# Reordering the conv attention's projected rows to query, value, key, with the bias column loaded separately

A Trainium2 kernel in raw Bass, reviewed for correctness before it was run.

## The reference

~~~python
import numpy as np
import jax
import jax.numpy as jnp
def _softmax(x, axis=-1):
    return jax.nn.softmax(x, axis=axis)
def _gelu(x):
    return jax.nn.gelu(x, approximate=True)
def _silu(x):
    return jax.nn.silu(x)
def _sigmoid(x):
    return jax.nn.sigmoid(x)
def _layernorm(x, axis=-1, eps=1e-05):
    m = jnp.mean(x, axis=axis, keepdims=True)
    v = jnp.var(x, axis=axis, keepdims=True)
    return (x - m) / jnp.sqrt(v + eps)
def _scatter_add(tgt, idx, src, axis=0):
    return tgt.at[idx].add(src)
def _segment_sum(src, seg, n):
    return jax.ops.segment_sum(src, seg, n)
kernel_name = 'mk_conv_attn_hybrid_d2_conv_nchw512_r2_37b21f'
def setup_inputs(seed: int=0):
    np.random.seed(seed)
    _w = jnp.asarray
    def _rec_inputs():
        import jax
        import jax.numpy as jnp
        _gk = jax.random.key(seed)
        x = -0.000125 + 0.9999 * jax.random.normal(jax.random.fold_in(_gk, 1), (16, 256, 32, 32), jnp.float32)
        return x
    x = _rec_inputs()
    def _L0_conv_setup():
        import jax, jax.numpy as jnp
        import numpy as np
        def conv1x1(x, W, b):
            return jnp.einsum('bchw,oc->bohw', x, W) + b[None, :, None, None]
        key = jax.random.key(seed)
        ks = jax.random.split(key, 10)
        B, C, H, W = (16, 256, 32, 32)
        c = C // 8
        s_in = 1.0 / np.sqrt(C)
        s_c = 1.0 / np.sqrt(c)
        return {'x': jax.random.normal(ks[0], (B, C, H, W), dtype=jnp.float32), 'Wq': jax.random.normal(ks[1], (c, C), dtype=jnp.float32) * s_in, 'bq': jax.random.normal(ks[2], (c,), dtype=jnp.float32) * 0.01, 'Wk': jax.random.normal(ks[3], (c, C), dtype=jnp.float32) * s_in, 'bk': jax.random.normal(ks[4], (c,), dtype=jnp.float32) * 0.01, 'Wv': jax.random.normal(ks[5], (c, C), dtype=jnp.float32) * s_in, 'bv': jax.random.normal(ks[6], (c,), dtype=jnp.float32) * 0.01, 'Wo': jax.random.normal(ks[7], (C, c), dtype=jnp.float32) * s_c, 'bo': jax.random.normal(ks[8], (C,), dtype=jnp.float32) * 0.01, 'gamma': jax.random.uniform(ks[9], (1,), dtype=jnp.float32)}
    _L0_conv_all = _L0_conv_setup()
    _L0_conv_in = {k: v for k, v in _L0_conv_all.items() if k in ('Wq', 'bq', 'Wk', 'bk', 'Wv', 'bv', 'Wo', 'bo', 'gamma')}
    del _L0_conv_all
    def _L1_attn_setup():
        import jax, jax.numpy as jnp
        import numpy as np
        B, S, D = (2, 1024, 256)
        H = 8
        G = 4
        LAMBDA_INIT = 0.2
        EPS = 1e-05
        key = jax.random.key(seed)
        ks = jax.random.split(key, 16)
        n = jax.random.normal
        return {'x': n(ks[0], (B, S, D), jnp.float32), 'K1_w': n(ks[1], (D, D), jnp.float32) * 0.02, 'K1_b': n(ks[2], (D,), jnp.float32) * 0.02, 'Q1_w': n(ks[3], (D, D), jnp.float32) * 0.02, 'K2_w': n(ks[4], (D, D), jnp.float32) * 0.02, 'K2_b': n(ks[5], (D,), jnp.float32) * 0.02, 'Q2_w': n(ks[6], (D, D), jnp.float32) * 0.02, 'V_w': n(ks[7], (D, D), jnp.float32) * 0.02, 'lambda_q1': n(ks[8], (H, 1), jnp.float32), 'lambda_k1': n(ks[9], (H, 1), jnp.float32), 'lambda_q2': n(ks[10], (H, 1), jnp.float32), 'lambda_k2': n(ks[11], (H, 1), jnp.float32), 'gn_w': jnp.ones((D,), jnp.float32), 'gn_b': jnp.zeros((D,), jnp.float32), 'out_w': n(ks[12], (D, D), jnp.float32) * 0.02, 'out_b': n(ks[13], (D,), jnp.float32) * 0.02}
    _L1_attn_all = _L1_attn_setup()
    _L1_attn_in = {k: v for k, v in _L1_attn_all.items() if k in ('K1_w', 'K1_b', 'Q1_w', 'K2_w', 'K2_b', 'Q2_w', 'V_w', 'lambda_q1', 'lambda_k1', 'lambda_q2', 'lambda_k2', 'gn_w', 'gn_b', 'out_w', 'out_b')}
    del _L1_attn_all
    def _L1_ffn_setup():
        import jax, jax.numpy as jnp
        import numpy as np
        B, T, D = (4, 512, 256)
        E, TOP_K, H = (8, 2, 128)
        key = jax.random.key(seed)
        ks = jax.random.split(key, 8)
        s = 0.02
        return {'x': jax.random.normal(ks[0], (B, T, D), dtype=jnp.float32), 'router': jax.random.normal(ks[1], (D, E), dtype=jnp.float32) * s, 'shared_gate': jax.random.normal(ks[2], (D, H), dtype=jnp.float32) * s, 'shared_up': jax.random.normal(ks[3], (D, H), dtype=jnp.float32) * s, 'shared_down': jax.random.normal(ks[4], (H, D), dtype=jnp.float32) * s, 'W_gate': jax.random.normal(ks[5], (E, D, H), dtype=jnp.float32) * s, 'W_up': jax.random.normal(ks[6], (E, D, H), dtype=jnp.float32) * s, 'W_down': jax.random.normal(ks[7], (E, H, D), dtype=jnp.float32) * s}
    _L1_ffn_all = _L1_ffn_setup()
    _L1_ffn_in = {k: v for k, v in _L1_ffn_all.items() if k in ('router', 'shared_gate', 'shared_up', 'shared_down', 'W_gate', 'W_up', 'W_down')}
    del _L1_ffn_all
    return {'x': x, 'L0_conv_Wq': _L0_conv_in['Wq'], 'L0_conv_bq': _L0_conv_in['bq'], 'L0_conv_Wk': _L0_conv_in['Wk'], 'L0_conv_bk': _L0_conv_in['bk'], 'L0_conv_Wv': _L0_conv_in['Wv'], 'L0_conv_bv': _L0_conv_in['bv'], 'L0_conv_Wo': _L0_conv_in['Wo'], 'L0_conv_bo': _L0_conv_in['bo'], 'L0_conv_gamma': _L0_conv_in['gamma'], 'L1_attn_K1_w': _L1_attn_in['K1_w'], 'L1_attn_K1_b': _L1_attn_in['K1_b'], 'L1_attn_Q1_w': _L1_attn_in['Q1_w'], 'L1_attn_K2_w': _L1_attn_in['K2_w'], 'L1_attn_K2_b': _L1_attn_in['K2_b'], 'L1_attn_Q2_w': _L1_attn_in['Q2_w'], 'L1_attn_V_w': _L1_attn_in['V_w'], 'L1_attn_lambda_q1': _L1_attn_in['lambda_q1'], 'L1_attn_lambda_k1': _L1_attn_in['lambda_k1'], 'L1_attn_lambda_q2': _L1_attn_in['lambda_q2'], 'L1_attn_lambda_k2': _L1_attn_in['lambda_k2'], 'L1_attn_gn_w': _L1_attn_in['gn_w'], 'L1_attn_gn_b': _L1_attn_in['gn_b'], 'L1_attn_out_w': _L1_attn_in['out_w'], 'L1_attn_out_b': _L1_attn_in['out_b'], 'L1_ffn_router': _L1_ffn_in['router'], 'L1_ffn_shared_gate': _L1_ffn_in['shared_gate'], 'L1_ffn_shared_up': _L1_ffn_in['shared_up'], 'L1_ffn_shared_down': _L1_ffn_in['shared_down'], 'L1_ffn_W_gate': _L1_ffn_in['W_gate'], 'L1_ffn_W_up': _L1_ffn_in['W_up'], 'L1_ffn_W_down': _L1_ffn_in['W_down']}
def reference(x, L0_conv_Wq, L0_conv_bq, L0_conv_Wk, L0_conv_bk, L0_conv_Wv, L0_conv_bv, L0_conv_Wo, L0_conv_bo, L0_conv_gamma, L1_attn_K1_w, L1_attn_K1_b, L1_attn_Q1_w, L1_attn_K2_w, L1_attn_K2_b, L1_attn_Q2_w, L1_attn_V_w, L1_attn_lambda_q1, L1_attn_lambda_k1, L1_attn_lambda_q2, L1_attn_lambda_k2, L1_attn_gn_w, L1_attn_gn_b, L1_attn_out_w, L1_attn_out_b, L1_ffn_router, L1_ffn_shared_gate, L1_ffn_shared_up, L1_ffn_shared_down, L1_ffn_W_gate, L1_ffn_W_up, L1_ffn_W_down):
    import jax
    import jax.numpy as jnp
    def _L0_conv_ref(x, Wq, bq, Wk, bk, Wv, bv, Wo, bo, gamma):
        import jax, jax.numpy as jnp
        import numpy as np
        def conv1x1(x, W, b):
            return jnp.einsum('bchw,oc->bohw', x, W) + b[None, :, None, None]
        B, C, H, W = x.shape
        c = Wq.shape[0]
        N = H * W
        queries = conv1x1(x, Wq, bq).reshape(B, c, N)
        keys = conv1x1(x, Wk, bk).reshape(B, N, c)
        attn = jax.nn.softmax(jnp.einsum('bcn,bnd->bcd', queries, keys), axis=-1)
        values = conv1x1(x, Wv, bv).reshape(B, c, N)
        out = jnp.einsum('bcd,bdn->bcn', attn, values).reshape(B, c, H, W)
        out = conv1x1(out, Wo, bo)
        return out * gamma + x
    def _L1_attn_ref(x, K1_w, K1_b, Q1_w, K2_w, K2_b, Q2_w, V_w, lambda_q1, lambda_k1, lambda_q2, lambda_k2, gn_w, gn_b, out_w, out_b):
        import jax, jax.numpy as jnp
        import numpy as np
        B, S, D = (2, 1024, 256)
        H = 8
        G = 4
        LAMBDA_INIT = 0.2
        EPS = 1e-05
        b, s, d = x.shape
        hd = d // H
        def heads(t):
            return t.reshape(b, s, H, hd).transpose(0, 2, 1, 3)
        q1 = heads(x @ Q1_w.T)
        k1 = heads(x @ K1_w.T + K1_b)
        q2 = heads(x @ Q2_w.T)
        k2 = heads(x @ K2_w.T + K2_b)
        v = heads(x @ V_w.T)
        scale = hd ** 0.5
        a1 = jax.nn.softmax(jnp.einsum('bhqd,bhkd->bhqk', q1, k1) / scale, axis=-1)
        a2 = jax.nn.softmax(jnp.einsum('bhqd,bhkd->bhqk', q2, k2) / scale, axis=-1)
        lam = jnp.exp(lambda_q1 * lambda_k1) - jnp.exp(lambda_q2 * lambda_k2) + LAMBDA_INIT
        attn = a1 - lam.reshape(1, H, 1, 1) * a2
        o = jnp.einsum('bhqk,bhkd->bhqd', attn, v)
        o = o.transpose(0, 2, 1, 3).reshape(b, s, d)
        xc = o.transpose(0, 2, 1).reshape(b, G, d // G, s)
        mu = xc.mean(axis=(2, 3), keepdims=True)
        var = xc.var(axis=(2, 3), keepdims=True)
        xn = ((xc - mu) * jax.lax.rsqrt(var + EPS)).reshape(b, d, s)
        xn = xn * gn_w[None, :, None] + gn_b[None, :, None]
        y = xn.transpose(0, 2, 1) @ out_w.T + out_b
        return y
    def _L1_ffn_ref(x, router, shared_gate, shared_up, shared_down, W_gate, W_up, W_down):
        import jax, jax.numpy as jnp
        import numpy as np
        B, T, D = (4, 512, 256)
        E, TOP_K, H = (8, 2, 128)
        b, t, d = x.shape
        n = b * t
        x_flat = x.reshape(n, d)
        shared_out = jax.nn.silu(x_flat @ shared_gate) * (x_flat @ shared_up) @ shared_down
        probs = jax.nn.softmax(x_flat @ router, axis=-1)
        topk_scores, topk_idx = jax.lax.top_k(probs, TOP_K)
        combine = jnp.zeros((n, E), dtype=x.dtype)
        combine = combine.at[jnp.arange(n)[:, None], topk_idx].set(topk_scores)
        gate = jax.nn.silu(jnp.einsum('nd,edh->enh', x_flat, W_gate))
        up = jnp.einsum('nd,edh->enh', x_flat, W_up)
        y = jnp.einsum('enh,ehd->end', gate * up, W_down)
        routed_out = jnp.einsum('ne,end->nd', combine, y)
        return (shared_out + routed_out).reshape(b, t, d)
    def _gn(v, G=32, eps=1e-05):
        B_, C_, H_, W_ = v.shape
        g = v.reshape(B_, G, C_ // G, H_, W_)
        m = jnp.mean(g, axis=(2, 3, 4), keepdims=True)
        s = jnp.var(g, axis=(2, 3, 4), keepdims=True)
        return ((g - m) / jnp.sqrt(s + eps)).reshape(v.shape)
    def _ln_c(v, eps=1e-06):
        m = jnp.mean(v, axis=1, keepdims=True)
        s = jnp.var(v, axis=1, keepdims=True)
        return (v - m) / jnp.sqrt(s + eps)
    def _ln_t(v, eps=1e-05):
        m = jnp.mean(v, axis=-1, keepdims=True)
        s = jnp.var(v, axis=-1, keepdims=True)
        return (v - m) / jnp.sqrt(s + eps)
    def _to_tokens(v):
        B_, C_, H_, W_ = v.shape
        return v.reshape(B_, C_, H_ * W_).transpose(0, 2, 1)
    def _from_tokens(t, like):
        B_, C_, H_, W_ = like.shape
        return t.transpose(0, 2, 1).reshape(B_, C_, H_, W_)
    x = _L0_conv_ref(x, L0_conv_Wq, L0_conv_bq, L0_conv_Wk, L0_conv_bk, L0_conv_Wv, L0_conv_bv, L0_conv_Wo, L0_conv_bo, L0_conv_gamma)
    t = _to_tokens(x)
    t = t + _L1_attn_ref(_ln_t(t), L1_attn_K1_w, L1_attn_K1_b, L1_attn_Q1_w, L1_attn_K2_w, L1_attn_K2_b, L1_attn_Q2_w, L1_attn_V_w, L1_attn_lambda_q1, L1_attn_lambda_k1, L1_attn_lambda_q2, L1_attn_lambda_k2, L1_attn_gn_w, L1_attn_gn_b, L1_attn_out_w, L1_attn_out_b)
    t = t + _L1_ffn_ref(_ln_t(t), L1_ffn_router, L1_ffn_shared_gate, L1_ffn_shared_up, L1_ffn_shared_down, L1_ffn_W_gate, L1_ffn_W_up, L1_ffn_W_down)
    x = _from_tokens(t, x)
    return x
_drawn_inputs = setup_inputs
def setup_inputs(seed=0):
    import zlib
    import numpy as np
    out = dict(_drawn_inputs(seed))
    spreads = {'L1_attn_gn_w': (1.0, 0.2), 'L1_attn_gn_b': (0.0, 0.318)}
    factors = {'L0_conv_bq': 2.896,
     'L0_conv_bk': 8.0,
     'L1_attn_K1_b': 8.0,
     'L1_attn_K2_b': 8.0,
     'L1_attn_out_b': 3.146,
     'L1_ffn_router': 8.0,
     'L1_ffn_shared_gate': 5.525,
     'L1_ffn_shared_up': 5.416,
     'L1_ffn_shared_down': 5.456,
     'L1_ffn_W_gate': 8.0,
     'L1_ffn_W_up': 8.0,
     'L1_ffn_W_down': 8.0}
    for name, (base, spread) in spreads.items():
        noise = np.random.default_rng([zlib.crc32(name.encode()), seed]).standard_normal(out[name].shape)
        drawn = base * np.exp(spread * noise) if base else spread * noise
        out[name] = jnp.asarray(drawn.astype(out[name].dtype))
    for name, factor in factors.items():
        out[name] = (out[name] * factor).astype(out[name].dtype)
    return out
~~~

## The kernel before

This version passed the check below.

Parts that the change does not touch are left out, as marked.

~~~python
from contextlib import ExitStack
import numpy as np
import concourse.bass as bass
from concourse import mybir
F32 = mybir.dt.float32
F32R = mybir.dt.float32r
ACT = mybir.ActivationFunctionType
ALU = mybir.AluOpType
AX = mybir.AxisListType
P = 128
B, C, N = 16, 256, 1024
CT = C // P
NT = N // P
HALF = 512
NH = N // HALF
CR = 32
NR = N // P
HEADS, HD = 8, 32
UNITS = 2 * HEADS
SCALE = float(HD) ** -0.5
E, HID = 8, 128
NE = E + 1
CQ = 256
AUX = 96
KS = AUX + 2
NST, NP, NS = 3, 4, 2
PAIRS = NT // 2
GROUPS = 3
def sum_groups(u):
    return ((0, 1, 2), (3, 4, 5), (6, 7)) if u < UNITS - 1 else ((0, 1, 2), (3, 4, 5))
def alone(u):
    return () if u < UNITS - 1 else (6, 7)
ADDED = [u * NT + kt for u in range(UNITS) for group in sum_groups(u) for kt in group[1:]]
LN_EPS = 1e-5
W_QK = 0
W_V = W_QK + 4 * CT * C
W_O = W_V + CT * C
W_R = W_O + CT * C
W_GU = W_R + CT * E
W_DOWN = W_GU + NE * 2 * CT * HID
W_SEL = W_DOWN + NE * C
W_SPLIT = W_SEL + E
F_QKV = 0
F_WO = F_QKV + CT * 3 * CR
F_ID = F_WO + C
F_BLK = F_ID + P
F_IDX = F_BLK + P
F_VEC = F_IDX + NT * E
(V_BVK, V_BO, V_GAM, V_K1B, V_K2B, V_GNW, V_GNB, V_OUTB, V_LAM) = (
    0, 1, 3, 4, 6, 8, 10, 12, 14)
F_ALL = F_VEC + V_LAM + 32
def adds(tile):
    u, kt = divmod(tile, NT)
    upto = max([kt] + [group[1] for group in sum_groups(u) if kt == group[0]])
    return sum(at <= u * NT + upto for at in ADDED)
def ones_after(u, pair):
    late = {2: (u, 0), 0: (u - 1, 1), 1: (u - 1, 2)}.get(pair)
    return [late] if late and late[0] >= 0 else []
AHEAD = NT + 4
PROJ_BESIDE = ((5, 1), (5, 2), (5, 3), (6, 0))
def back_bank(i, k):
    return (0, 1, 4, 5)[k] if i else (k + 2) % 4
def ring_order():
    before = [("proj", t) for t in range(4)] + [("score", 0, q) for q in range(NT)] + [("turn", 0)]
    before += [("score", *divmod(n, NT)) for n in range(NT, AHEAD)]
    beside = {}
    for u in range(UNITS):
        for pair in range(PAIRS):
            beside[u, pair] = [("turn", u + 1)] if 2 * pair == 2 * NT - AHEAD and u + 1 < UNITS else []
# ... lines 70 to 76 left out
BEFORE, BESIDE = ring_order()
RING = BEFORE + [item for place in sorted(BESIDE) for item in BESIDE[place]]
RING_AT = {item: n for n, item in enumerate(RING)}
SLOT_USES = [len(range(s, UNITS, NST)) for s in range(NST)]
STACK_DMAS, AUX_DMAS = 5, 2
DVE_STEPS = 148
RECIP_AT, HEAD_AT = (4, 5), 6
RECIPS = len(RECIP_AT)
FIRST_STEPS = 14
NORM_AT = (UNITS - 1, 0)
def build(nc, x, w_split, w_full, out):
    ctx = ExitStack()
    with ctx:
        def sb(name, shape, dt=F32):
            return ctx.enter_context(nc.sbuf_tensor(name, shape, dt))
        def sem(name):
            return ctx.enter_context(nc.semaphore(name))
# ... lines 94 to 97 left out
        gbo = sb("gamma_bo", [P, CT])
        nlam = sb("minus_lambda", [P, HEADS])
        xin = sb("x_tile", [P, CT, N])
        res = sb("residual", [P, CT, N])
        xh = sb("act_hi", [P, CT, N], F32R)
        xl = sb("act_lo", [P, CT, N], F32R)
        stage = sb("stage", [P, 2, 4, N])
        stack = sb("stack", [P, NST, 2, N], F32R)
        probs = sb("probs", [P, NP, N])
        psums = sb("prob_sums", [P, NS, N])
        vt = sb("v_tokens", [P, NT, C])
        ocm = xin
        oh = sb("o_head", [P, 2, CQ])
        rec = sb("recip_sum", [P, CQ])
        comb_t = stack[:, NST - 1, 0, :]
        nm = sb("minus_max", [P, 2, NT])
        mrow = sb("max_rows", [NT, 2, P], F32R)
        small = sb("small", [P, 160])
        route = sb("route", [P, 6, NT * E])
        ot = route[:, 0:4, :].rearrange("p a n -> p (a n)")
        flat = stage[:, :, :, :].rearrange("p a t n -> p (a t n)")
        xt = flat[:, 0:NT * C].rearrange("p (t c) -> p t c", t=NT)
        vkq_sb = flat[0:3 * CR, 4096:4096 + N]
        vk_sb = vkq_sb[0:2 * CR, :]
        qt_sb = flat[:, 5120:5120 + NR * CR].rearrange("p (r c) -> p r c", r=NR)
        kt_sb = flat[:, 5376:5376 + NR * CR].rearrange("p (r c) -> p r c", r=NR)
        a2_sb = flat[0:CR, 5632:5632 + C]
        at_sb = flat[0:CR, 5888:5888 + 5 * CR].rearrange("p (a c) -> p a c", a=5)
        on_sb = flat[:, 0:CT * N].rearrange("p (t n) -> p t n", t=CT)
        raw_rest = probs[:, :, :].rearrange("p s n -> p (s n)")[:, 0:W_SPLIT - W_DOWN]
        th = flat[:, 0:2 * HALF].rearrange("p (s n) -> p s n", s=2)
        hid = flat[:, 1024:1024 + 2 * HALF].rearrange("p (s n) -> p s n", s=2)
        hh, hl = (stack[:, slot, 0, :].rearrange("p (s n) -> p s n", s=2) for slot in range(2))
        gu = flat[:, 2048:2048 + HALF]
        guu = flat[:, 2560:2560 + HALF]
        lrow = flat[:, 3072:3072 + N]
        last_out = flat[:, 3072:3072 + CT * HALF].rearrange("p (t n) -> p t n", t=CT)
        ps = ctx.enter_context(nc.psum_tensor("psum", [P, 8, HALF], F32))
        def wide(slot):
            return ps[:, 2 - 2 * slot:4 - 2 * slot, :]
        def ident():
            return wf[:, F_ID:F_ID + P]
        def vec(c, n=1, rows=P):
            return wf[0:rows, F_VEC + c:F_VEC + c + n]
        def conv_small(c):
# ... lines 143 to 158 left out
        proj_hi = sem("proj_hi")
        stack_in = [sem(f"stack_in{s}") for s in range(NST)]
        aux_in = [sem(f"aux_in{s}") for s in range(NST)]
        st_full, p_ready, pv_done = sem("st_filled"), sem("probs_ready"), sem("pv_done")
        sum_pool, ones_done = sem("sum_by_pool"), sem("ones_done")
        o_free, oh_ready = sem("o_free"), sem("o_head_ready")
        o_in = [sem(f"o_in{s}") for s in range(2)]
        g_stat, g_full, g_var, g_sd, g_coef = sem("gn_stat"), sem("gn_filled"), sem("gn_var"), sem("gn_sd"), sem("gn_coefficients")
        on_ready, on_hi, on_lo = sem("on_ready"), sem("on_hi"), sem("on_lo")
        y1_full, y1_ready = sem("y1_filled"), sem("y1_ready")
        r_full, r_rows, r_z, r_exp, r_comb = sem("router_filled"), sem("router_rows"), sem("router_z"), sem("router_exp"), sem("combine_ready")
        cb_full, cb_hi, cb_lo = sem("combine_filled"), sem("combine_hi"), sem("combine_lo")
        f_full, f_th, f_hid, f_hi, f_lo, f_down, f_out = (
            sem("ffn_filled"), sem("ffn_tanh"), sem("ffn_hidden"), sem("ffn_hidden_hi"), sem("ffn_hidden_lo"), sem("ffn_down"), sem("ffn_out"))
        block = ctx.enter_context(nc.Block())
        @block.sync
        def _(sp):
            sp.dma_start(wf[:, :], w_full).then_inc(full_in, 16)
            sp.dma_start(flat[:, 0:W_DOWN], w_split[:, 0:W_DOWN]).then_inc(raw_in, 16)
            sp.dma_start(raw_rest, w_split[:, W_DOWN:W_SPLIT]).then_inc(raw_in, 16)
            sp.dma_start(xin[:, :, :], x[0].rearrange("(t p) n -> p t n", p=P)).then_inc(x_in, 16)
            def load_keys(n):
                sp.wait_ge(vk_ready, n * NH + NH)
                sp.dma_start(kt_sb.rearrange("p r c -> p (r c)"), vk_sb[CR:2 * CR, :]
                             .rearrange("p (a n) -> p a n", a=4)).then_inc(kt_in, 16)
            load_keys(0)
            def batch(b, following):
                def load_stack(u):
                    s, rows, m = u % NST, slice(HD * (u // 2 % 4), HD * (u // 2 % 4) + HD), u % 2
                    st = stack[:, s, :, :].bitcast(F32)
                    q_parts = ((st[HD:2 * HD, 0, :], stage[rows, 1, 2 * m, :]),
                               (st[2 * HD:3 * HD, 0, :], stage[rows, 0, 2 * m, :]))
                    k_parts = ((st[0:HD, :, :], stage[rows, 0, 2 * m:2 * m + 2, :]),
                               (st[HD:2 * HD, 1, :], stage[rows, 0, 2 * m + 1, :]),
                               (st[2 * HD:3 * HD, 1, :], stage[rows, 1, 2 * m + 1, :]))
                    for t, parts in ((2 * m, q_parts), (2 * m + 1, k_parts)):
                        if u < 2:
                            sp.wait_ge(ring_free, b * len(RING) + RING_AT["proj", t] + 1)
                        elif u >= NST and t == 2 * m:
                            sp.wait_ge(st_full, b * 2 * UNITS * NT + (u - NST + 1) * 2 * NT)
                        for dst, src in parts:
                            sp.dma_start(dst, src).then_inc(stack_in[s], 16)
                def load_aux(u):
                    sp.wait_ge(ring_free, b * len(RING) + RING_AT["turn", u] + 1)
                    for part in range(2):
                        sp.dma_start(stack[AUX + part:AUX + part + 1, u % NST, 0, :].bitcast(F32)
                                     .rearrange("p (t n) -> p t n", t=NT),
                                     mrow[:, part, :].bitcast(F32)).then_inc(aux_in[u % NST], 16)
                def save_head(h):
                    sp.wait_ge(oh_ready, b * HEADS + h + 1)
                    for c in range(4):
                        sp.dma_start(ocm[HD * (h % 4):HD * (h % 4) + HD, h // 4, c * CQ:(c + 1) * CQ],
# ... lines 211 to 221 left out
                save_head(HEADS - 1)
                sp.wait_ge(on_lo, b * NH * CT + NH * CT)
                sp.dma_start(xin[:, :, :], x[following].rearrange("(t p) n -> p t n", p=P)).then_inc(x_in, 16)
                load_keys(b + 1)
                for half in range(NH):
                    sp.wait_ge(f_out, b * NH * CT + CT + CT * (half + 1))
                    cols = slice(half * HALF, (half + 1) * HALF)
                    sp.dma_start(out[b].rearrange("(t p) n -> p t n", p=P)[:, :, cols],
# ... lines 230 to 232 left out
            batch(B - 1, B - 1)
            sp.wait_ge(y_out[0], B * 16)
            sp.wait_ge(y_out[1], (B + 1) * 16)
        @block.gpsimd
        def _(pool):
# ... lines 238 to 247 left out
                        n = u * GROUPS + g
                        total = psums[:, n % NS, :]
                        for kt in group[1:]:
                            k = u * NT + kt
                            pool.wait_ge(p_ready, b * 2 * UNITS * NT + 2 * k + 2)
                            if kt == group[1] and n >= NS:
                                pool.wait_ge(ones_done, b * UNITS * GROUPS + n - NS + 1)
                            if kt > group[1]:
                                pool.wait_ge(sum_pool, b * len(ADDED) + adds(k) - 1)
                            first = probs[:, (k - 1) % NP, :] if kt == group[1] else total
                            nc.gpsimd.tensor_tensor(total, first, probs[:, k % NP, :], ALU.add).then_inc(sum_pool, 1)
                        if g == 0 and u % 2 and u >= 3:
                            add_head((u - 3) // 2)
        @block.scalar
        def _(act):
            act.wait_ge(raw_in, 32)
            nc.scalar.activation(wh[:, 0:W_DOWN], flat[:, 0:W_DOWN], ACT.Copy).then_inc(setup, 1)
            nc.scalar.activation(wh[:, W_DOWN:W_SPLIT], raw_rest, ACT.Copy).then_inc(setup, 1)
            act.wait_ge(full_in, 16)
            act.wait_ge(setup_step, 2)
            nc.scalar.activation(small[:, 16:32], small[:, 0:16], ACT.Exp).then_inc(setup_step, 1)
            def conv_vk(n, half):
                act.wait_ge(vk_full, n * NH + half + 1)
                nc.scalar.activation(vkq_sb[:, half * HALF:(half + 1) * HALF], ps[0:3 * CR, 2 + half, :],
                                     ACT.Identity, bias=vec(V_BVK, rows=3 * CR)).then_inc(vk_ready, 1)
            def conv_exp(n):
                act.wait_ge(a_max, n + 1)
                nc.scalar.activation(at_sb[:, 0, :], ps[0:CR, 7, C:C + CR], ACT.Exp, bias=conv_small(0),
                                     accum_out=conv_small(1)).then_inc(a_exp, 1)
            act.wait_ge(setup, 7)
            conv_vk(0, 0)
            conv_vk(0, 1)
            conv_exp(0)
            def normalise(n, i):
                act.wait_ge(t_var, n * 2 + i + 1)
                nc.scalar.activation(small[:, 64:72], small[:, 56:64], ACT.Sqrt).then_inc(t_sd, 1)
                act.wait_ge(t_rs, n * 2 + i + 1)
                for k in range(2):
                    for tt in (2 * k, 2 * k + 1):
                        last = nc.scalar.activation(
                            xt[:, tt, :], ps[:, 6 + k, (tt % 2) * C:(tt % 2 + 1) * C], ACT.Identity,
                            bias=small[:, 80 + tt:81 + tt], scale=small[:, 72 + tt:73 + tt])
                    last.then_inc(n_act, 1)
            normalise(0, 0)
            with act.Fori(0, B) as b:
                def layer_norm(i):
                    for k in range(4):
                        act.wait_ge(back_full, b * 8 + 4 * i + k + 1)
                        cols = slice((k // 2) * HALF, (k // 2 + 1) * HALF)
                        nc.scalar.activation(xh[:, k % 2, cols], ps[:, back_bank(i, k), :], ACT.Copy).then_inc(back_hi, 1)
                layer_norm(0)
                def project(n):
                    g, t = divmod(n, 4)
                    act.wait_ge(ring_full, b * len(RING) + RING_AT["proj", n] + 1)
                    dst = stage[:, 0, t, :].bitcast(F32R)
                    src = wide(RING_AT["proj", n] % 2).rearrange("p h n -> p (h n)")
# ... lines 304 to 308 left out
                    ins.then_inc(proj_hi, 1)
                act.wait_ge(y_out[1], b * 16 + 16)
                for t in range(4):
                    project(t)
                for k in range(4):
                    act.wait_ge(v_full, b * 4 + k + 1)
                    nc.scalar.activation(vt[:, 2 * k:2 * k + 2, :],
                                         ps[:, 4 + k, :].rearrange("p (t c) -> p t c", t=2),
                                         ACT.Copy).then_inc(v_ready, 1)
                for u in range(UNITS):
                    for kt in range(NT):
                        k = u * NT + kt
                        if k >= NP:
                            act.wait_ge(pv_done, b * UNITS * NT + k - NP + 1)
                            if k == NP or adds(k - NP) > adds(k - NP - 1):
                                act.wait_ge(sum_pool, b * len(ADDED) + adds(k - NP))
                        for half in range(2):
                            act.wait_ge(st_full, b * 2 * UNITS * NT + 2 * k + half + 1)
                            nc.scalar.activation(probs[:, k % NP, half * HALF:(half + 1) * HALF],
                                                 ps[:, 4 + half, :], ACT.Exp).then_inc(p_ready, 1)
                        for item in BESIDE[u, kt // 2] if kt % 2 == 0 else []:
                            if item[0] == "proj":
                                if item[1] == 4:
                                    for s in range(NST):
                                        done = len(range(s, 8, NST))
                                        act.wait_ge(stack_in[s], (b * SLOT_USES[s] + done) * STACK_DMAS * 16)
                                project(item[1])
                def norm_coefficients(t):
                    act.wait_ge(g_var, b * CT + t + 1)
                    nc.scalar.activation(small[:, 104 + t:105 + t], small[:, 102 + t:103 + t], ACT.Sqrt,
                                         bias=small[:, 111:112]).then_inc(g_sd, 1)
                    act.wait_ge(g_coef, b * CT + t + 1)
                def norm_heads(t, half, dst):
                    return nc.scalar.activation(dst[:, t, half * HALF:(half + 1) * HALF], ocm[:, t, half * HALF:(half + 1) * HALF],
                                                ACT.Identity, scale=small[:, 106 + t:107 + t], bias=small[:, 108 + t:109 + t])
                norm_coefficients(0)
                for s in range(2):
                    act.wait_ge(o_in[s], (b * (HEADS // 2) + HEADS // 4) * 4 * 16)
                for half in range(NH):
                    norm_heads(0, half, on_sb)
                    norm_heads(0, half, xh).then_inc(on_hi, 1)
                norm_coefficients(1)
                for s in range(2):
                    act.wait_ge(o_in[s], (b + 1) * (HEADS // 2) * 4 * 16)
                for half in range(NH):
                    norm_heads(1, half, xh).then_inc(on_hi, 1)
                normalise(b, 1)
                layer_norm(1)
                for half in range(NH):
                    conv_vk(b + 1, half)
                act.wait_ge(r_z, b + 1)
                nc.scalar.activation(route[:, 1, :], route[:, 0, :], ACT.Exp).then_inc(r_exp, 1)
                def hidden_hi(i):
                    act.wait_ge(f_hid, b * NH * NE + i + 1)
                    if i >= 2:
                        act.wait_ge(f_down, b * NH * NE + i - 1)
                    nc.scalar.activation(hh[:, i % 2, :], hid[:, i % 2, :], ACT.Copy).then_inc(f_hi, 1)
                for i in range(NH * NE):
                    if i == 3:
                        nc.scalar.activation(last_out, res[:, :, HALF:N], ACT.Copy).then_inc(res_saved, 1)
                    if i == 1:
                        act.wait_ge(cb_full, b + 1)
                        nc.scalar.activation(comb_t[0:E, :], ps[0:E, 0:2, :].rearrange("p h n -> p (h n)"),
                                             ACT.Copy).then_inc(cb_hi, 1)
                    if i == NE + 1:
                        conv_exp(b + 1)
                    act.wait_ge(f_full, b * NH * NE + i + 1)
                    if i >= 2:
                        act.wait_ge(f_hid, b * NH * NE + i - 1)
                    nc.scalar.activation(th[:, i % 2, :], ps[:, 2 + 3 * (i % 2), :], ACT.Tanh,
                                         scale=0.5).then_inc(f_th, 1)
# ... lines 380 to 384 left out
        def _(dve):
            v = nc.vector
            dve.wait_ge(full_in, 16)
            lam = wf[:, F_VEC + V_LAM:F_VEC + V_LAM + 32].rearrange("p (m a h) -> p m a h", m=2, a=2)
            for m in range(2):
                v.tensor_tensor(small[:, 8 * m:8 * m + 8], lam[:, m, 0, :], lam[:, m, 1, :],
                                ALU.mult).then_inc(setup_step, 1)
            v.tensor_scalar(gbo[:, :], vec(V_BO, 2), vec(V_GAM), None, ALU.mult).then_inc(setup, 1)
            dve.wait_ge(setup_step, 3)
            v.tensor_tensor(small[:, 40:48], small[:, 24:32], small[:, 16:24], ALU.subtract).then_inc(setup_step, 1)
            dve.wait_ge(setup_step, 4)
            v.tensor_scalar(nlam[:, :], small[:, 40:48], -0.2, None, ALU.add).then_inc(setup, 1)
            dve.wait_ge(setup, 4)
            v.tensor_tensor(wl[:, 0:W_DOWN], flat[:, 0:W_DOWN], wh[:, 0:W_DOWN], ALU.subtract).then_inc(setup, 1)
            v.tensor_tensor(wl[:, W_DOWN:W_SEL], raw_rest[:, 0:W_SEL - W_DOWN], wh[:, W_DOWN:W_SEL],
                            ALU.subtract).then_inc(setup, 1)
            dve.wait_ge(setup, 6)
            v.memset(small[:, 111:112], LN_EPS).then_inc(setup, 1)
            v.memset(small[:, 1:2], 0.0).then_inc(f_out, CT)
            v.memset(small[:, 0:1], 0.0).then_inc(y_out[1], 16)
            def conv_q(n):
                dve.wait_ge(q_full, n + 1)
                v.tensor_copy(qt_sb, ps[:, 7, 0:NR * CR].rearrange("p (r c) -> p r c", r=NR)).then_inc(q_ready, 1)
            def conv_max(n):
                dve.wait_ge(a_full, n + 1)
                v.tensor_reduce(conv_small(0), ps[0:CR, 7, C:C + CR], AX.X, ALU.max, negate=True).then_inc(a_max, 1)
            def conv_probs(n):
                dve.wait_ge(a_exp, n + 1)
                v.reciprocal(conv_small(2), conv_small(1)).then_inc(a_rec, 1)
                dve.wait_ge(a_rec, n + 1)
                v.tensor_scalar(at_sb[:, 1:5, :], at_sb[:, 0:1, :].broadcast_to([CR, 4, CR]), conv_small(2),
                                None, ALU.mult).then_inc(a_ready, 1)
            def conv_wo(n):
                dve.wait_ge(a2_full, n + 1)
                v.tensor_scalar(a2_sb, ps[0:CR, 7, 0:C], vec(V_GAM, rows=CR), None, ALU.mult).then_inc(a2_ready, 1)
            def residual(n, half):
                cols = slice(half * HALF, (half + 1) * HALF)
                for t in range(CT):
                    k = CT * half + t
                    dve.wait_ge(c_full, n * 4 + 1 + k)
                    v.scalar_tensor_tensor(res[:, t, cols], ps[:, 2 + k, :], gbo[:, t:t + 1], xin[:, t, cols],
                                           ALU.add, ALU.add).then_inc(x_used, 1)
            conv_q(0)
            conv_max(0)
            conv_probs(0)
            conv_wo(0)
            for half in range(NH):
                residual(0, half)
            taken = [0]
            def link_from(base, ins):
                taken[0] += 1
                ins.then_inc(step, 1)
                dve.wait_ge(step, base + taken[0])
            def statistics(n, i, base):
# ... lines 439 to 450 left out
                v.scalar_tensor_tensor(small[:, 88:96], small[:, 88:96], 0.25, small[:, 88:96],
                                       ALU.mult, ALU.mult).then_inc(step, 1)
                taken[0] += 1
                link_from(base, v.tensor_scalar(small[:, 48:56], small[:, 48:56], 1.0 / C, LN_EPS, ALU.mult, ALU.add))
                v.tensor_tensor(small[:, 56:64], small[:, 48:56], small[:, 88:96], ALU.add).then_inc(t_var, 1)
            def normalise(n, i, base):
                dve.wait_ge(t_sd, n * 2 + i + 1)
                link_from(base, v.reciprocal(small[:, 72:80], small[:, 64:72]))
                v.scalar_tensor_tensor(small[:, 80:88], small[:, 40:48], -0.5, small[:, 72:80],
                                       ALU.mult, ALU.mult).then_inc(t_rs, 1)
                dve.wait_ge(t_rs, n * 2 + i + 1)
                for k in range(2, 4):
# ... lines 463 to 470 left out
            with dve.Fori(0, B) as b:
# ... lines 472 to 482 left out
                def ring_step(item):
# ... lines 484 to 494 left out
                    elif item[0] == "score":
                        _, u, q = item
                        v.tensor_reduce(nm[:, u % 2, q:q + 1], flat_in, AX.X, ALU.max,
                                        negate=True).then_inc(ring_free, 1)
                    else:
                        u = item[1]
# ... lines 501 to 515 left out
                def head_out(u):
                    h, bank = u // 2, 6 + u % 2
                    dve.wait_ge(step, base + taken[0])
                    if u % 2 == 0:
                        if h >= 2:
                            dve.wait_ge(o_in[h % 2], (b * (HEADS // 2) + h // 2) * 4 * 16)
                        v.tensor_tensor(oh[:, h % 2, :], ps[:, bank, 0:CQ], rec[:, :], ALU.mult).then_inc(o_free, 1)
                    else:
                        if h:
                            dve.wait_ge(oh_ready, b * HEADS + h)
                        v.scalar_tensor_tensor(ot[:, :], ps[:, bank, 0:CQ], nlam[:, h:h + 1], rec[:, :],
                                               ALU.mult, ALU.mult).then_inc(o_free, 1)
                def head_statistics(h):
                    dve.wait_ge(oh_ready, b * HEADS + h + 1)
# ... lines 530 to 541 left out
                def norm_variance(t):
                    dve.wait_ge(g_full, b * CT + t + 1)
                    groups = ps[:, 2 + 2 * t, 0:4].rearrange("p (a s) -> p a s", s=2)
                    for side in range(2):
                        rows = slice(64 * side, 64 * side + 64)
                        v.tensor_copy(small[rows, 96 + 2 * t:98 + 2 * t], groups[rows, :, side]).then_inc(step, 1)
                        taken[0] += 1
                    dve.wait_ge(step, base + taken[0])
                    mean, square = small[:, 96 + 2 * t:97 + 2 * t], small[:, 97 + 2 * t:98 + 2 * t]
                    v.scalar_tensor_tensor(small[:, 102 + t:103 + t], mean, mean, square, ALU.mult, ALU.subtract,
                                           reverse1=True).then_inc(g_var, 1)
                def norm_rest(t):
                    scale, mean = small[:, 106 + t:107 + t], small[:, 96 + 2 * t:97 + 2 * t]
# ... lines 555 to 602 left out
                for half in range(NH):
                    cols = slice(half * HALF, (half + 1) * HALF)
                    v.tensor_scalar(on_sb[:, 1, cols], ocm[:, 1, cols], small[:, 107:108],
                                    small[:, 109:110], ALU.mult, ALU.add).then_inc(on_ready, 1)
                    dve.wait_ge(on_ready, b * NH + half + 1)
                    norm_low(1, half)
# ... lines 609 to 641 left out
                link(v.tensor_tensor(r3(2), r3(2), r3(3), ALU.add))
                v.tensor_tensor(r3(5), r3(2), r3(0), ALU.mult).then_inc(r_comb, 1)
                def hidden_lo(i):
                    dve.wait_ge(f_hi, b * NH * NE + i + 1)
# ... lines 646 to 652 left out
                for i in range(NH * NE):
# ... lines 654 to 672 left out
                    if e == 0:
                        v.scalar_tensor_tensor(hid[:, i % 2, :], gu, 0.5, ps[:, bank + 1, :],
                                               ALU.mult, ALU.mult).then_inc(f_hid, 1)
                    else:
                        link(v.tensor_tensor(guu, gu, ps[:, bank + 1, :], ALU.mult))
                        v.tensor_tensor(hid[:, i % 2, :], guu, ps[:, bank + 2, :], ALU.mult).then_inc(f_hid, 1)
                    if i:
                        hidden_lo(i - 1)
# ... lines 681 to 689 left out
                sum_out(1)
                assert taken[0] == DVE_STEPS, taken[0]
        @block.tensor
        def _(pe):
            mm = nc.tensor.matmul
            def split_mm(dst, w, wn, act_cols, first=True, last=True):
                n, ins = 0, None
                for kt in range(CT):
                    for wt, xx in ((wh, xh), (wl, xh), (wh, xl)):
                        ins = mm(dst, wt[:, w + kt * wn[0]:w + kt * wn[0] + wn[1]], xx[:, kt, act_cols],
                                 start=(first and n == 0), stop=(last and n == 3 * CT - 1))
                        n += 1
                return ins
            pe.wait_ge(full_in, 16)
            pe.wait_ge(setup, 6)
            pe.wait_ge(filled, 2)
            wqvk = wf[:, F_QKV:F_QKV + CT * 3 * CR].rearrange("p (t w) -> p t w", t=CT)
            def conv_q(n):
                rows = slice(2 * CR, 3 * CR)
                qr = vkq_sb[rows, :].rearrange("p (m r) -> p r m", r=NR)
                for r in range(NR):
                    last = nc.tensor.transpose(ps[:, 7, r * CR:(r + 1) * CR], qr[:, r, :],
                                               wf[rows, F_ID + 2 * CR:F_ID + 3 * CR])
                last.then_inc(q_full, 1)
            def conv_vk(n, half):
                if half == 0:
                    pe.wait_ge(x_in, n * 16 + 16)
                for kt in range(CT):
                    last = mm(ps[0:3 * CR, 2 + half, :], wqvk[:, kt, :],
                              xin[:, kt, half * HALF:(half + 1) * HALF], start=(kt == 0), stop=(kt == CT - 1))
                last.then_inc(vk_full, 1)
            def conv_scores(n):
                pe.wait_ge(q_ready, n + 1)
                pe.wait_ge(kt_in, n * 16 + 16)
                for r in range(NR):
                    last = mm(ps[0:CR, 7, C:C + CR], qt_sb[:, r, :], kt_sb[:, r, :], start=(r == 0), stop=(r == NR - 1))
                last.then_inc(a_full, 1)
            def conv_wo(n):
                pe.wait_ge(a_ready, n + 1)
                mm(ps[:, 7, 0:C], at_sb[:, 1:5, :].rearrange("p a c -> p (a c)"), wf[0:CR, F_WO:F_WO + C],
                   start=True, stop=True).then_inc(a2_full, 1)
            def conv_last(k):
                mm(ps[:, 2 + k, :], a2_sb[:, (k % 2) * P:(k % 2 + 1) * P],
                   vk_sb[0:CR, (k // 2) * HALF:(k // 2 + 1) * HALF], start=True, stop=True).then_inc(c_full, 1)
            for half in range(NH):
                conv_vk(0, half)
            pe.wait_ge(vk_ready, NH)
            conv_q(0)
            conv_scores(0)
            conv_wo(0)
            pe.wait_ge(a2_ready, 1)
            for k in range(4):
                conv_last(k)
            def tokens(n, i):
                for tt in range(NT):
                    if tt % 4 == 0:
                        pe.wait_ge((x_used, y1_ready)[i], n * 4 + tt // 2 + 2)
                    for ct in range(CT):
                        last = nc.tensor.transpose(ps[:, 4 + (tt // 2 + 2) % 4, (tt % 2) * C + ct * P:(tt % 2) * C + ct * P + P],
                                                   res[:, ct, tt * P:(tt + 1) * P], ident())
                    if tt % 2:
                        last.then_inc(t_full, 1)
            tokens(0, 0)
            with pe.Fori(0, B) as b:
# ... lines 754 to 817 left out
                def norm_groups(t):
                    pe.wait_ge(g_stat, b * CT + t + 1)
                    mm(ps[:, 2 + 2 * t, 0:4], wf[:, F_BLK:F_BLK + P], small[:, 88 + 4 * t:92 + 4 * t],
                       start=True, stop=True).then_inc(g_full, 1)
                def values(tt):
                    n = 0
# ... lines 824 to 835 left out
                for u in range(UNITS):
                    s = u % NST
                    pe.wait_ge(aux_in[s], (b * SLOT_USES[s] + u // NST + 1) * AUX_DMAS * 16)
                    for pair in range(PAIRS):
                        for kt in (2 * pair, 2 * pair + 1):
                            k = u * NT + kt
                            for half in range(NH):
                                if k >= 1:
                                    pe.wait_ge(p_ready, b * 2 * UNITS * NT + 2 * k + half - 1)
                                mm(ps[:, 4 + half, :], stack[0:KS, s, 1, kt * P:(kt + 1) * P],
                                   stack[0:KS, s, 0, half * HALF:(half + 1) * HALF], start=True,
                                   stop=True).then_inc(st_full, 1)
                            if kt % 2 == 0:
                                for item in BESIDE[u, pair]:
# ... lines 850 to 892 left out
                for i in range(NH * NE):
                    half, e = divmod(i, NE)
                    cols = slice(half * HALF, (half + 1) * HALF)
                    if i == 0:
                        pe.wait_ge(vk_ready, b * NH + 2 * NH)
                    if i == NE + 1:
                        conv_scores(b + 1)
# ... lines 900 to 913 left out
                    if i == NE + 2:
                        pe.wait_ge(a2_ready, b + 2)
                    if e:
                        last = mm(ps[:, bank + 2, :], wh[:, W_SEL + e - 1:W_SEL + e].broadcast_to([P, P]), comb_t[:, cols],
# ... lines 918 to 932 left out
def kernel(**inputs):
# ... lines 934 to 936 left out
    def by_rows(w):
        return w.reshape(CT, P, -1).transpose(1, 0, 2).reshape(P, -1)
    def spread(vec):
        return np.broadcast_to(vec.reshape(1, -1), (P, vec.size))
    def column(vec):
        return vec.reshape(-1, P).T
    def pad(w):
        return np.concatenate([w, np.zeros((P - w.shape[0], w.shape[1]), np.float32)])
    L0, L1, L2 = "L0_conv_", "L1_attn_", "L1_ffn_"
    parts = [by_rows(a[L1 + n].T) for n in ("Q1_w", "K1_w", "Q2_w", "K2_w", "V_w", "out_w")]
    parts.append(by_rows(a[L2 + "router"]))
    parts += [by_rows(a[L2 + "shared_gate"]), by_rows(a[L2 + "shared_up"])]
    for e in range(E):
        parts += [by_rows(a[L2 + "W_gate"][e]), by_rows(a[L2 + "W_up"][e])]
    parts += [a[L2 + "shared_down"]] + [a[L2 + "W_down"][e] for e in range(E)]
    sel = np.zeros((P, E), np.float32)
    for e in range(E):
        sel[e, e] = sel[32 + e, e] = 0.5
    parts.append(sel)
    w_split = np.ascontiguousarray(np.concatenate(parts, 1))
    qvk = np.concatenate([a[L0 + "Wv"].T, a[L0 + "Wk"].T, a[L0 + "Wq"].T], 1)
    blk = np.full((P, P), 1 / (4 * P), np.float32)
    idx = np.tile(E - np.arange(E, dtype=np.float32), (P, NT))
    full = [by_rows(qvk)]
    full += [pad(a[L0 + "Wo"].T), np.eye(P, dtype=np.float32), blk, idx]
    full += [pad(np.concatenate([a[L0 + n] for n in ("bv", "bk", "bq")])[:, None]), column(a[L0 + "bo"]),
             spread(a[L0 + "gamma"]), column(a[L1 + "K1_b"]), column(a[L1 + "K2_b"]), column(a[L1 + "gn_w"]),
             column(a[L1 + "gn_b"]), column(a[L1 + "out_b"])]
    full += [spread(a[L1 + "lambda_" + n]) for n in ("q1", "k1", "q2", "k2")]
    w_full = np.ascontiguousarray(np.concatenate(full, 1))
    arrays = {"x_dram": np.ascontiguousarray(a["x"].reshape(B, C, N)), "w_split_dram": w_split,
              "w_full_dram": w_full}
    nc = bacc.Bacc("TRN2", target_bir_lowering=False, num_devices=1)
    args = [nc.dram_tensor(k, w.shape, mybir.dt.from_np(w.dtype), kind="ExternalInput").ap()
            for k, w in arrays.items()]
    out = nc.dram_tensor("y_dram", (B, C, N), F32, kind="ExternalOutput").ap()
    build(nc, *args, out)
    r = run_bass_kernel_spmd(nc, [arrays], core_ids=[0])
    return r.results[0]["y_dram"].reshape(B, C, 32, 32)
~~~

## The change

The convolutional attention projects queries, values and keys in one pass. This version stacks them as q, v, k on partitions 0-31, 32-63 and 64-95, so that the query transposes start at partition 0. The combined output weight moves to partitions 32-63 to meet the values there. The bias column for the new order is assembled in `small` by two short DMAs, one from a new `V_BQ` row of the packed weights and one from the existing value/key column.

~~~diff
--- before.py
+++ after.py
@@ -45,11 +45,11 @@
 F_ID = F_WO + C
 F_BLK = F_ID + P
 F_IDX = F_BLK + P
 F_VEC = F_IDX + NT * E
-(V_BVK, V_BO, V_GAM, V_K1B, V_K2B, V_GNW, V_GNB, V_OUTB, V_LAM) = (
-    0, 1, 3, 4, 6, 8, 10, 12, 14)
-F_ALL = F_VEC + V_LAM + 32
+(V_BVK, V_BO, V_GAM, V_K1B, V_K2B, V_GNW, V_GNB, V_OUTB, V_LAM, V_BQ) = (
+    0, 1, 3, 4, 6, 8, 10, 12, 14, 46)
+F_ALL = F_VEC + V_BQ + CR
 def adds(tile):
     u, kt = divmod(tile, NT)
     upto = max([kt] + [group[1] for group in sum_groups(u) if kt == group[0]])
     return sum(at <= u * NT + upto for at in ADDED)
@@ -112,17 +112,17 @@
         comb_t = stack[:, NST - 1, 0, :]
         nm = sb("minus_max", [P, 2, NT])
         mrow = sb("max_rows", [NT, 2, P], F32R)
         small = sb("small", [P, 160])
+        bqvk = small[0:3 * CR, 36:37]
         route = sb("route", [P, 6, NT * E])
         ot = route[:, 0:4, :].rearrange("p a n -> p (a n)")
         flat = stage[:, :, :, :].rearrange("p a t n -> p (a t n)")
         xt = flat[:, 0:NT * C].rearrange("p (t c) -> p t c", t=NT)
-        vkq_sb = flat[0:3 * CR, 4096:4096 + N]
-        vk_sb = vkq_sb[0:2 * CR, :]
+        qvk_sb = flat[0:3 * CR, 4096:4096 + N]
         qt_sb = flat[:, 5120:5120 + NR * CR].rearrange("p (r c) -> p r c", r=NR)
         kt_sb = flat[:, 5376:5376 + NR * CR].rearrange("p (r c) -> p r c", r=NR)
-        a2_sb = flat[0:CR, 5632:5632 + C]
+        a2_sb = flat[CR:2 * CR, 5632:5632 + C]
         at_sb = flat[0:CR, 5888:5888 + 5 * CR].rearrange("p (a c) -> p a c", a=5)
         on_sb = flat[:, 0:CT * N].rearrange("p (t n) -> p t n", t=CT)
         raw_rest = probs[:, :, :].rearrange("p s n -> p (s n)")[:, 0:W_SPLIT - W_DOWN]
         th = flat[:, 0:2 * HALF].rearrange("p (s n) -> p s n", s=2)
@@ -173,14 +173,17 @@
         block = ctx.enter_context(nc.Block())
         @block.sync
         def _(sp):
             sp.dma_start(wf[:, :], w_full).then_inc(full_in, 16)
+            sp.dma_start(bqvk[0:CR], w_full[0:1, F_VEC + V_BQ:F_VEC + V_BQ + CR].rearrange("o c -> c o"), allow_slow_non_contiguous=True).then_inc(full_in, 16)
+            sp.dma_start(bqvk[CR:3 * CR], w_full[0:2 * CR, F_VEC + V_BVK:F_VEC + V_BVK + 1],
+                         allow_slow_non_contiguous=True).then_inc(full_in, 16)
             sp.dma_start(flat[:, 0:W_DOWN], w_split[:, 0:W_DOWN]).then_inc(raw_in, 16)
             sp.dma_start(raw_rest, w_split[:, W_DOWN:W_SPLIT]).then_inc(raw_in, 16)
             sp.dma_start(xin[:, :, :], x[0].rearrange("(t p) n -> p t n", p=P)).then_inc(x_in, 16)
             def load_keys(n):
                 sp.wait_ge(vk_ready, n * NH + NH)
-                sp.dma_start(kt_sb.rearrange("p r c -> p (r c)"), vk_sb[CR:2 * CR, :]
+                sp.dma_start(kt_sb.rearrange("p r c -> p (r c)"), qvk_sb[2 * CR:3 * CR, :]
                              .rearrange("p (a n) -> p a n", a=4)).then_inc(kt_in, 16)
             load_keys(0)
             def batch(b, following):
                 def load_stack(u):
@@ -262,15 +265,15 @@
         def _(act):
             act.wait_ge(raw_in, 32)
             nc.scalar.activation(wh[:, 0:W_DOWN], flat[:, 0:W_DOWN], ACT.Copy).then_inc(setup, 1)
             nc.scalar.activation(wh[:, W_DOWN:W_SPLIT], raw_rest, ACT.Copy).then_inc(setup, 1)
-            act.wait_ge(full_in, 16)
+            act.wait_ge(full_in, 48)
             act.wait_ge(setup_step, 2)
             nc.scalar.activation(small[:, 16:32], small[:, 0:16], ACT.Exp).then_inc(setup_step, 1)
             def conv_vk(n, half):
                 act.wait_ge(vk_full, n * NH + half + 1)
-                nc.scalar.activation(vkq_sb[:, half * HALF:(half + 1) * HALF], ps[0:3 * CR, 2 + half, :],
-                                     ACT.Identity, bias=vec(V_BVK, rows=3 * CR)).then_inc(vk_ready, 1)
+                nc.scalar.activation(qvk_sb[:, half * HALF:(half + 1) * HALF], ps[0:3 * CR, 2 + half, :],
+                                     ACT.Identity, bias=bqvk).then_inc(vk_ready, 1)
             def conv_exp(n):
                 act.wait_ge(a_max, n + 1)
                 nc.scalar.activation(at_sb[:, 0, :], ps[0:CR, 7, C:C + CR], ACT.Exp, bias=conv_small(0),
                                      accum_out=conv_small(1)).then_inc(a_exp, 1)
@@ -415,9 +418,9 @@
                 v.tensor_scalar(at_sb[:, 1:5, :], at_sb[:, 0:1, :].broadcast_to([CR, 4, CR]), conv_small(2),
                                 None, ALU.mult).then_inc(a_ready, 1)
             def conv_wo(n):
                 dve.wait_ge(a2_full, n + 1)
-                v.tensor_scalar(a2_sb, ps[0:CR, 7, 0:C], vec(V_GAM, rows=CR), None, ALU.mult).then_inc(a2_ready, 1)
+                v.tensor_scalar(a2_sb, ps[CR:2 * CR, 7, 0:C], wf[CR:2 * CR, F_VEC + V_GAM:F_VEC + V_GAM + 1], None, ALU.mult).then_inc(a2_ready, 1)
             def residual(n, half):
                 cols = slice(half * HALF, (half + 1) * HALF)
                 for t in range(CT):
                     k = CT * half + t
@@ -704,13 +707,12 @@
             pe.wait_ge(setup, 6)
             pe.wait_ge(filled, 2)
             wqvk = wf[:, F_QKV:F_QKV + CT * 3 * CR].rearrange("p (t w) -> p t w", t=CT)
             def conv_q(n):
-                rows = slice(2 * CR, 3 * CR)
-                qr = vkq_sb[rows, :].rearrange("p (m r) -> p r m", r=NR)
+                qr = qvk_sb[0:CR, :].rearrange("p (m r) -> p r m", r=NR)
                 for r in range(NR):
                     last = nc.tensor.transpose(ps[:, 7, r * CR:(r + 1) * CR], qr[:, r, :],
-                                               wf[rows, F_ID + 2 * CR:F_ID + 3 * CR])
+                                               wf[0:CR, F_ID:F_ID + CR])
                 last.then_inc(q_full, 1)
             def conv_vk(n, half):
                 if half == 0:
                     pe.wait_ge(x_in, n * 16 + 16)
@@ -729,9 +731,9 @@
                 mm(ps[:, 7, 0:C], at_sb[:, 1:5, :].rearrange("p a c -> p (a c)"), wf[0:CR, F_WO:F_WO + C],
                    start=True, stop=True).then_inc(a2_full, 1)
             def conv_last(k):
                 mm(ps[:, 2 + k, :], a2_sb[:, (k % 2) * P:(k % 2 + 1) * P],
-                   vk_sb[0:CR, (k // 2) * HALF:(k // 2 + 1) * HALF], start=True, stop=True).then_inc(c_full, 1)
+                   qvk_sb[CR:2 * CR, (k // 2) * HALF:(k // 2 + 1) * HALF], start=True, stop=True).then_inc(c_full, 1)
             for half in range(NH):
                 conv_vk(0, half)
             pe.wait_ge(vk_ready, NH)
             conv_q(0)
@@ -953,17 +955,17 @@
     for e in range(E):
         sel[e, e] = sel[32 + e, e] = 0.5
     parts.append(sel)
     w_split = np.ascontiguousarray(np.concatenate(parts, 1))
-    qvk = np.concatenate([a[L0 + "Wv"].T, a[L0 + "Wk"].T, a[L0 + "Wq"].T], 1)
+    qvk = np.concatenate([a[L0 + "Wq"].T, a[L0 + "Wv"].T, a[L0 + "Wk"].T], 1)
     blk = np.full((P, P), 1 / (4 * P), np.float32)
     idx = np.tile(E - np.arange(E, dtype=np.float32), (P, NT))
     full = [by_rows(qvk)]
     full += [pad(a[L0 + "Wo"].T), np.eye(P, dtype=np.float32), blk, idx]
-    full += [pad(np.concatenate([a[L0 + n] for n in ("bv", "bk", "bq")])[:, None]), column(a[L0 + "bo"]),
+    full += [pad(np.concatenate([a[L0 + "bv"], a[L0 + "bk"]])[:, None]), column(a[L0 + "bo"]),
              spread(a[L0 + "gamma"]), column(a[L1 + "K1_b"]), column(a[L1 + "K2_b"]), column(a[L1 + "gn_w"]),
              column(a[L1 + "gn_b"]), column(a[L1 + "out_b"])]
-    full += [spread(a[L1 + "lambda_" + n]) for n in ("q1", "k1", "q2", "k2")]
+    full += [spread(a[L1 + "lambda_" + n]) for n in ("q1", "k1", "q2", "k2")] + [spread(a[L0 + "bq"])]
     w_full = np.ascontiguousarray(np.concatenate(full, 1))
     arrays = {"x_dram": np.ascontiguousarray(a["x"].reshape(B, C, N)), "w_split_dram": w_split,
               "w_full_dram": w_full}
     nc = bacc.Bacc("TRN2", target_bir_lowering=False, num_devices=1)
~~~

## The check

The check is the build for the chip, then a run in the instruction-level simulator with its race detector on. The run must end, and the outputs must be finite and agree with the reference within bounds. The ways it can end:

A. it passes
B. a data race: two accesses to the same memory (SBUF, PSUM or DRAM) that nothing orders, a PSUM bank conflict among them
C. a semaphore race: a wait that different increments can meet, or an increment or clear that is not ordered with a wait and can change what the wait sees
D. deadlock or hang: instructions wait on each other for ever, whether the build finds the cycle, the simulator stops, or the run times out
E. NaN or inf turns up in an output or on the way
F. wrong values: finite, but they differ from the reference by more than the check allows
G. a read of memory that was never written or still holds another tile's data, or an access out of bounds
H. the build refuses the kernel: no space, an operand or instruction that the hardware rules do not allow, or a check of the builder such as low-precision accumulation
I. the chip stops the program with an error

## The review, before the run

**Layout.** The host packs `Wq, Wv, Wk`, so `conv_vk` leaves q, v, k in rows 0-31, 32-63, 64-95 of `qvk_sb`. `conv_q` reads `qvk_sb[0:CR]` with the identity block `wf[0:CR, F_ID:F_ID + CR]`, which matches. `load_keys` takes rows 64-95, the keys.

`conv_wo` multiplies by `at_sb[:, 1:5, :]`, four copies of the attention matrix. PSUM rows 32-63 therefore hold the same product as rows 0-31. DVE scales those rows by gamma, which `spread` put on every partition, into `a2_sb` at partitions 32-63. `conv_last` contracts that with `qvk_sb[CR:2 * CR]`. Both operands start at partition 32, an allowed row-tile position.

**Bias.** Row 0 of `V_BQ` becomes a 32-partition column for q. `w_full[0:2 * CR, ... V_BVK]` supplies bv then bk to partitions 32-95. The order agrees with the projection. `V_BQ` = 14 + 32 = 46, and the host appends `spread(bq)` directly after the lambdas, so offsets agree.

**Space.** `F_ALL` grows from 814 to 846 floats, 128 bytes per partition. Adding the visible tensors, with `wh` and `wl` at about 40 KB each, gives roughly 212.7 KB against about 208 KiB usable. This is tight, but it seems to fit. The hidden allocation lines leave some doubt.

**Reuse.** `a2_sb` keeps its columns 5632-5887 and only changes partitions. `th`, `hid`, `gu`, `guu`, `lrow` and `last_out` all lie below column 4096. Column 36 of `small` is outside every visible slice (0:32, 40:96, 96:112). `conv_small` is hidden.

**Semaphores in the loop.** The counts of `vk_ready`, `kt_in`, `a2_ready` and `c_full` are unchanged, since no instruction inside the loop was added or removed.

**`full_in`, the least trusted place.** It used to have one producer, the load of `wf`, adding 16. Now three DMAs on the sync queue each add 16, issued back to back with no wait between them:
- `sp.dma_start(wf[:, :], w_full).then_inc(full_in, 16)`, about 433 KB
- `bqvk[0:CR]`, 128 bytes
- `bqvk[CR:3 * CR]`, 256 bytes

ScalarE was updated to `act.wait_ge(full_in, 48)`, which needs all three and is sound. VectorE still opens with `dve.wait_ge(full_in, 16)`, and TensorE still has `pe.wait_ge(full_in, 16)`.

A value of 16 no longer identifies the `wf` load. Either short DMA can supply it, or a mixture of engine increments from all three. The Trainium skill page "DMA: Bandwidth & Descriptors" says that DMAs of one issuing engine do not complete in FIFO order, and that transfers in flight on one semaphore can fill each other's count. Issuing `wf` first is therefore no protection.

Directly after its wait, VectorE reads `lam`, a view of `wf`, for the lambda products, and then `vec(V_BO, 2)` and `vec(V_GAM)` for `gbo`. Nothing else orders those reads after the large load. ScalarE's wait for 48 does not help, because ScalarE's `Exp` comes after VectorE's products through `setup_step` 2.

TensorE's data is safe through `setup` 6. That count needs `nlam`, which needs the `Exp` behind 48. Its own wait on 16 is still ambiguous.

The rest of the kernel avoids this pattern: `raw_in` is awaited at its full 32, and `o_in`, `stack_in` and `aux_in` are split by slot. The first complaint should be about the wait that several unordered increments can meet. If the tool checks memory accesses first, the same fault appears as a race on `wf`.

**Numerics.** The arithmetic is unchanged. Only the row order differs.

Chances: A 10%, B 18%, C 60%, D 1%, E 2%, F 2%, G 2%, H 4%, I 1%.

Forecast: C

## The result

The version failed with a semaphore race.

~~~text
SemaphoreRace: DVE (I-3165) waits for semaphore $101 full_weights_in >= 16, which can be met by SP (I-52) (incremented it to 16) and also by SP (I-54) (incremented it to 48): on hardware the wait may pass after either.
~~~

## The repair

A later version passed the same check. Against the failing version:

~~~diff
--- before.py
+++ after.py
@@ -381,19 +381,19 @@
                     nc.scalar.activation(th[:, i % 2, :], ps[:, 2 + 3 * (i % 2), :], ACT.Tanh,
                                          scale=0.5).then_inc(f_th, 1)
                     if i:
                         hidden_hi(i - 1)
                 hidden_hi(NH * NE - 1)
                 normalise(b + 1, 0)
         @block.vector
         def _(dve):
             v = nc.vector
-            dve.wait_ge(full_in, 16)
+            dve.wait_ge(full_in, 48)
             lam = wf[:, F_VEC + V_LAM:F_VEC + V_LAM + 32].rearrange("p (m a h) -> p m a h", m=2, a=2)
             for m in range(2):
                 v.tensor_tensor(small[:, 8 * m:8 * m + 8], lam[:, m, 0, :], lam[:, m, 1, :],
                                 ALU.mult).then_inc(setup_step, 1)
             v.tensor_scalar(gbo[:, :], vec(V_BO, 2), vec(V_GAM), None, ALU.mult).then_inc(setup, 1)
             dve.wait_ge(setup_step, 3)
             v.tensor_tensor(small[:, 40:48], small[:, 24:32], small[:, 16:24], ALU.subtract).then_inc(setup_step, 1)
             dve.wait_ge(setup_step, 4)
             v.tensor_scalar(nlam[:, :], small[:, 40:48], -0.2, None, ALU.add).then_inc(setup, 1)
@@ -697,19 +697,19 @@
             mm = nc.tensor.matmul
             def split_mm(dst, w, wn, act_cols, first=True, last=True):
                 n, ins = 0, None
                 for kt in range(CT):
                     for wt, xx in ((wh, xh), (wl, xh), (wh, xl)):
                         ins = mm(dst, wt[:, w + kt * wn[0]:w + kt * wn[0] + wn[1]], xx[:, kt, act_cols],
                                  start=(first and n == 0), stop=(last and n == 3 * CT - 1))
                         n += 1
                 return ins
-            pe.wait_ge(full_in, 16)
+            pe.wait_ge(full_in, 48)
             pe.wait_ge(setup, 6)
             pe.wait_ge(filled, 2)
             wqvk = wf[:, F_QKV:F_QKV + CT * 3 * CR].rearrange("p (t w) -> p t w", t=CT)
             def conv_q(n):
                 qr = qvk_sb[0:CR, :].rearrange("p (m r) -> p r m", r=NR)
                 for r in range(NR):
                     last = nc.tensor.transpose(ps[:, 7, r * CR:(r + 1) * CR], qr[:, r, :],
                                                wf[0:CR, F_ID:F_ID + CR])
                 last.then_inc(q_full, 1)
~~~

## Which parts matter

Each of these was run through the same check:

- only the part of the repair at lines 390 to 390 (from `dve.wait_ge(full_in, 16)`) of the failing version: failed with a semaphore race ("SemaphoreRace: PE (I-4868) waits for semaphore $101 full_weights_in >= 16, which can be met by SP (I-52) (incremented it to 16) and also by SP (I-54) (incremented it to 48): on hardware the wait may pass after either.")
- only the part of the repair at lines 706 to 706 (from `pe.wait_ge(full_in, 16)`) of the failing version: failed with a semaphore race, as before

## Why

**The fault.** The change makes three DMAs raise one semaphore, but raises only one of the three visible waits on it. The sync engine issues these back to back, with no wait between them:
- `sp.dma_start(wf[:, :], w_full).then_inc(full_in, 16)`
- the load of `bqvk[0:CR]`, also `then_inc(full_in, 16)`
- the load of `bqvk[CR:3 * CR]`, also `then_inc(full_in, 16)`

Counted in code order, the semaphore goes to 16, 32 and 48. That fits the message: I-52 took it to 16 and I-54 took it to 48. It never goes higher, because the loads stand outside every loop.

In the earlier version the `wf` load was the only producer, so 16 meant that `wf` had landed. With three producers, 16 is one third of the total and names none of them. ScalarE was moved to `act.wait_ge(full_in, 48)`. VectorE kept `dve.wait_ge(full_in, 16)` and TensorE kept `pe.wait_ge(full_in, 16)`. The checker stops at the VectorE wait: it "can be met by SP (I-52) (incremented it to 16) and also by SP (I-54) (incremented it to 48)".

**How 16 can come too early.** Each DMA's 16 is made up of increments of one from the DMA engines that carry it. If about six engines have finished their shares of all three loads, the count has passed 16 while the other engines may still be writing `wf`. VectorE then reads `lam`, `vec(V_BO, 2)` and `vec(V_GAM)`, all views of `wf`. On the printed lines nothing else orders its first products after that load, since ScalarE's `Exp` waits for those products through `act.wait_ge(setup_step, 2)`.

**The repair.** Both remaining waits go to 48. That count needs the full 16 of all three loads, so neither can be met by only some of them.

The part runs show that both lines are needed to pass:
- With only the VectorE line, the check fails at TensorE's wait (I-4868) with the same two producers.
- With only the TensorE line, it fails with a semaphore race as before.

The two lines differ in what they protect. For VectorE the change is a cure, because its next instructions read `wf`. For TensorE the printed lines already gave an order. `pe.wait_ge(setup, 6)` needs the increment on `nlam`, which waits through `setup_step` for ScalarE's `Exp`, which follows ScalarE's wait for 48. There the new value removes an ambiguous wait that the checker objects to, and no unprotected read of `wf` is visible behind it.

The repair touches nothing else. The new row order, the contents of the bias column, `a2_sb` on partitions 32-63 and the changed transposes stay as they were in the version that passes, so they have no part in the failure. The two bias loads matter here as added producers of `full_in`.

**Not settled.** The message names I-52 and I-54 but not the load between them, and the evidence does not say why. A separate semaphore for the two bias loads, with ScalarE waiting on both, should also remove the ambiguity (not run).

## On a chip

Harm is possible on a chip: VectorE could compute `gbo` and the lambda products from parts of `wf` that had not landed, and so give wrong values with no error. This rests on the code and on the Trainium skill page "DMA: Bandwidth & Descriptors", which says that DMAs in flight on one semaphore can fill each other's count; no chip run is shown. TensorE's wait looks harmless on the printed lines, because of `setup` 6.

## The review in hindsight

The review was right, in letter and in place. The deciding step was to count the producers of `full_in` and then visit every consumer: "ScalarE was updated to `act.wait_ge(full_in, 48)`", while VectorE and TensorE kept 16. It also separated the two old waits correctly. It called TensorE's data safe through `setup` 6 but its wait "still ambiguous", and the run with only the VectorE line repaired failed at exactly that wait.

One sentence is looser than its support: "Either short DMA can supply it". By the page's rules for splitting a copy, both short loads should use 16 engines, as `wf` does. An engine's increment lands only after that engine's earlier writes. A whole 16 from one short load would then come after `wf`. The mixture of increments, which the review names next, is the route that holds.

## What to carry to other kernels

When a change adds a DMA to an existing semaphore, list every wait on that semaphore in every engine's stream and check which increments can meet each one. Where the DMAs are in flight together and nothing before the wait orders its engine after any of them, as here, a wait needs the total of all of them, or the new DMA needs its own semaphore, on which the readers of its data wait. A wait that the new DMA's issue itself depends on cannot be raised in this way, since it would then wait for itself. The first DMA issued is not thereby the one that supplies the first 16, since increments of DMAs in flight together can mix. A wait whose data is ordered some other way must still be unambiguous: the check here refused TensorE's wait too.
